# A change to a kernel

A Trainium2 kernel in raw Bass. Each change is traced through the code before it is run; then its result is given, and at the end why.

## The inputs

The reference program's inputs, by name, type and shape:

~~~text
x: float32 [6250, 128]
src: int32 [100000]
dst: int32 [100000]
edge_attr_128: float32 [100000, 128]
edge_type_16: int32 [100000]
edge_type_4: int32 [100000]
edge_weight: float32 [100000]
L0_gnn_Wq1: float32 [128, 128]
L0_gnn_bq1: float32 [128]
L0_gnn_Wk1: float32 [128, 128]
L0_gnn_bk1: float32 [128]
L0_gnn_Wv1: float32 [128, 128]
L0_gnn_bv1: float32 [128]
L0_gnn_We1: float32 [1, 128]
L0_gnn_Ws1: float32 [128, 128]
L0_gnn_bs1: float32 [128]
L0_gnn_Wq2: float32 [128, 128]
L0_gnn_bq2: float32 [128]
L0_gnn_Wk2: float32 [128, 128]
L0_gnn_bk2: float32 [128]
L0_gnn_Wv2: float32 [128, 128]
L0_gnn_bv2: float32 [128]
L0_gnn_We2: float32 [1, 128]
L0_gnn_Ws2: float32 [128, 128]
L0_gnn_bs2: float32 [128]
L1_gnn_W1: float32 [256, 256]
L1_gnn_b1: float32 [256]
L1_gnn_W2: float32 [256, 128]
L1_gnn_b2: float32 [128]
L1_gnn_ln_gamma: float32 [128]
L1_gnn_ln_beta: float32 [128]
L2_gnn_edge_embeddings: float32 [16, 32]
L2_gnn_basis_s: float32 [8, 288]
L2_gnn_coef_s: float32 [16, 8]
L2_gnn_b_s: float32 [16]
L2_gnn_basis_r: float32 [8, 288]
L2_gnn_coef_r: float32 [16, 8]
L2_gnn_b_r: float32 [16]
L3_gnn_W1: float32 [4, 128, 128]
L3_gnn_root1: float32 [128, 128]
L3_gnn_b1: float32 [128]
L3_gnn_W2: float32 [4, 128, 128]
L3_gnn_root2: float32 [128, 128]
L3_gnn_b2: float32 [128]
~~~

## The kernel

This version passes the check below. Parts that the changes do not touch are left out, as marked.

~~~python
from contextlib import ExitStack
import concourse.bass as bass
import numpy as np
from concourse import mybir
F32, BF16, I32 = mybir.dt.float32, mybir.dt.bfloat16, mybir.dt.int32
ALU, ACT, AX = mybir.AluOpType, mybir.ActivationFunctionType, mybir.AxisListType
P = 128
N, E, D = 6250, 100000, 128
H, C = 4, 32
R16, R4, RD, NBASIS = 16, 4, 32, 8
NW = -(-N // P)
NPAD = NW * P
# ... lines 13 to 15 left out
SLOTS = 2 * STEPS
SB = -(-SLOTS // P)
SP = SB * P
CB = 20
CP = CB // 2
NCH = -(-SLOTS // CB)
NCH += NCH % 2
NPAIR = NCH // 2
assert NCH * CB <= SP and CB % 4 == 0
TC = -(-NTP // P)
RP = 56
RC = 8
LAPS = -(-NTP // RP)
TILES = 2 * RP * LAPS
# ... lines 30 to 36 left out
QW = H * KC
ACCW = D + 2 * H
# ... lines 39 to 46 left out
        self.sem, self.base = sem, base
    def at(self, n):
        return self.base + n
def gnn_program(nc, a, out):
    ctx = ExitStack()
    signals = {}
    used = {}
    def signal(name):
        if name not in signals:
            signals[name] = Signal(ctx.enter_context(nc.semaphore(name)), 1 if name in FROM_ONE else 0)
        return signals[name]
    def stage_end(**counts):
        for name, n in counts.items():
            signals[name].base += n
    def dram(name, shape, dt):
        return nc.dram_tensor(name, shape, dt).ap()
    def chain(engine, sig, base=0):
        count = [0]
        def link(ins):
            count[0] += 1
            ins.then_inc(sig.sem, 1)
            engine.wait_ge(sig.sem, sig.at(base + count[0]))
        link.count = count
        return link
    kv_table = dram("kv_table", (NPAD, KVW), F32)
    v_steps = dram("v_steps", (P, NCH * CB * D), F32)
    skip_rows = dram("skip_rows", (P, NW * D), F32)
# ... lines 74 to 79 stand in the diff
        def sb(stack, name, shape, dt=F32):
            used[name] = used.get(name, 0) + 1
            return stack.enter_context(nc.sbuf_tensor(f"{name}_{used[name]}", shape, dt))
        def pb(stack, name, shape, dt=F32):
            used[name] = used.get(name, 0) + 1
            return stack.enter_context(nc.psum_tensor(f"{name}_{used[name]}", shape, dt))
        x = sb(ctx, "x", [P, NW * D])
        ident = sb(ctx, "ident", [P, P])
        iota_row = sb(ctx, "iota_row", [P, P])
        iota_col = sb(ctx, "iota_col", [P, 1])
        ones = sb(ctx, "ones", [P, P])
        window_of = sb(ctx, "window_of", [1, SP // 2], I32)
        pair_of = sb(ctx, "pair_of", [1, SP // 2], I32)
# ... lines 93 to 110 stand in the diff
                ones_b = sb(done, "ones_b", [P, P], BF16)
                steps_row = sb(done, "steps_row", [P, SP])
# ... lines 113 to 115 left out
                last_i = sb(done, "last_i", [P, TC], I32)
                lastw_i = sb(done, "lastw_i", [P, TC], I32)
                last = sb(done, "last", [P, TC])
# ... lines 119 to 128 left out
                tmp = sb(done, "tmp", [P, SP])
                src_t = sb(done, "src_t", [P, SP])
# ... lines 131 to 136 stand in the diff
                ext = sb(done, "ext", [P, 2])
                ext2 = sb(done, "ext2", [2, 1])
                ext_d = sb(done, "ext_d", [2, 2])
                ext_b = sb(done, "ext_b", [P, 4])
                ps_row = pb(done, "ps_row", [P, 1024])
                ps_t = pb(done, "ps_t", [P, 512])
                ps_e = pb(done, "ps_e", [P, 2 * 1024])
                loaded, gathered, chained, counted, turned, copied, stored, ext_s = (
# ... lines 145 to 150 left out
                to_turn = [(dl, dloc_e), (ew_t, ew_e), (et16_t, et16_e), (src_t, src_i)]
                half = SP // 2
                LAYOUT_T = 150
                with nc.Block() as block:
                    @block.sync
                    def _(sp):
                        for name in FROM_ONE:
                            sp.sem_inc(signal(name).sem, 1)
                        loads = [(x[:, :], a["x"]), (ident[:, :], a["c_ident"]), (iota_row[:, :], a["c_iota_row"]),
# ... lines 160 to 164 left out
                        for to, of in loads:
# ... lines 166 to 172 stand in the diff
                        link(dve.memset(ones[:, :], 1.0))
                        link(dve.memset(ones_b[:, :], 1.0))
                        dve.wait_ge(loaded.sem, 16 * 12)
                        link(dve.scalar_tensor_tensor(src4_tiles[:, :], src_tiles[:, :], float(R4), et4_tiles[:, :],
# ... lines 177 to 261 left out
                    def _(act_e):
                        for n, (_, to) in enumerate(to_turn):
                            act_e.wait_ge(turned.sem, n + 2)
                            at = n % 2 * 1024
                            act_e.copy(to[:, :].rearrange("e (p b) -> e b p", b=SB),
                                       ps_e[:, at:at + SP].rearrange("e (b p) -> e b p", b=SB)).then_inc(copied.sem, 1)
                    @block.gpsimd
                    def _(pool):
                        pool.wait_ge(idx_ready.sem, 1)
                        for b in range(SB):
                            at = bass.IndirectOffsetOnAxis(ap=tile_t_i[:, b:b + 1], axis=0)
                            pool.indirect_dma_start(pk[:, b, :, :].rearrange("p f e -> p (f e)"), None,
                                                    a["int_rows"], at).then_inc(gathered.sem, 16)
                            pool.indirect_dma_start(blocked(ew_t)[:, b, :], None, a["ew_rows"], at)\
                                .then_inc(gathered.sem, 16)
        def project(src, w_all, cols, load, n_loads, stores, window, group, n_links, first=None,
                    act_window=None, keep=None):
# ... lines 279 to 335 left out
                    def _(pool):
                        with pool.Fori(0, NG) as g:
                            pool.wait_ge(turned.sem, turned.at(g))
                            pool.tensor_copy(xg[:, :], src[:, bass.ds(g * (G * D), G * D)]).then_inc(got.sem, 1)
# ... lines 340 to 398 left out
                w_all = sb(done, "w_all", [P, 4 * D])
# ... lines 400 to 417 left out
                def first(dve, link):
                    link(dve.memset(kv_out[:, :], 0.0))
# ... lines 420 to 439 left out
        def conv_scores(qsplit, alpha):
            done = ExitStack()
            with done:
# ... lines 443 to 462 left out
                GQ = CB // 4
                with nc.Block() as block:
# ... lines 465 to 480 left out
                    def _(sp):
                        with sp.Fori(0, NPAIR) as i:
                            for k in range(2):
                                sp.wait_ge(gathered[k].sem, gathered[k].at((i + 1) * (16 * CB)))
                                sp.dma_start(v_steps.rearrange("p (s c) -> p s c", c=D)[:, bass.ds((i * 2 + k) * CB, CB), :],
                                             kv4[:, k, :, 0:D]).then_inc(spilled[k].sem, 16)
                                sp.wait_ge(spilled[k].sem, spilled[k].at((i + 1) * 16))
                                sp.sem_inc(values_out[k].sem, 1)
# ... lines 489 to 501 left out
                    def _(pe):
                        with pe.Fori(0, NPAIR) as i:
                            for k in range(2):
# ... lines 505 to 508 left out
                                for q in range(GQ):
# ... lines 510 to 514 left out
                                    for s in range(4):
                                        for part in range(3):
                                            last_mm = pe.matmul(ps4[:, (k * GQ + q) % 2, s, 0:QW], st4[:, k, q * 4 + s, :],
                                                                q_of(ws[(q * 4 + s) // 2], part), start=(part == 0), stop=(part == 2))
                                    last_mm.then_inc(qe_made.sem, 1)
                    @block.vector
                    def _(dve):
                        dve.memset(alpha[:, NCH * CB * H:], 0.0)
                        with dve.Fori(0, NPAIR) as i:
                            for k in range(2):
                                dve.wait_ge(dl_in[k].sem, dl_in[k].at((i + 1) * 16))
                                dve.wait_ge(qe_used.sem, qe_used.at(2 * GQ * i))
                                dve.tensor_scalar(st4[:, k].rearrange("p s e -> p (s e)"), dl3[:, k, :], iota_col[:, :],
                                                  None, ALU.is_equal).then_inc(st_made[k].sem, 1)
# ... lines 529 to 536 left out
                                                  prod3.rearrange("p s (h c) -> p s h c", h=H),
                                                  AX.X, ALU.add).then_inc(summed[k].sem, 1)
# ... lines 539 to 545 stand in the diff
            with done:
                a_t = sb(done, "a_t", [P, heads * SP])
                f_t = sb(done, "f_t", [P, lanes * SP])
# ... lines 549 to 567 left out
                with nc.Block() as block:
                    @block.tensor
                    def _(pe):
                        for h in range(heads):
# ... lines 572 to 576 left out
                            last_mm.then_inc(turned_in.sem, 1)
                        for back in range(2):
                            pe.wait_ge(ready.sem, ready.at(2 * back + 1))
                            pe.transpose(ps_c[0:lanes, 0:P], ends[:, :], ident[:, :])
                            pe.transpose(ps_c[0:lanes, P:2 * P], totals[:, :], ident[:, :]).then_inc(turned.sem, 1)
# ... lines 582 to 678 left out
                    def _(act_e):
                        act_e.wait_ge(ready.sem, ready.at(5))
                        for h in range(heads):
                            act_e.activation(a3[:, h, :], a3[:, h, :], ACT.Exp).then_inc(weighed.sem, 1)
                        for h in range(heads):
                            act_e.wait_ge(out_turned.sem, out_turned.at(h + 1))
                            act_e.copy(s3.rearrange("e (p b) h -> e b p h", b=SB)[:, :, :, h],
                                       ps_a[:, h % 2 * 1024:h % 2 * 1024 + SP].rearrange("e (b p) -> e b p", b=SB))\
# ... lines 687 to 702 stand in the diff
                    if ring:
                        engine.wait_ge(stepped.sem, stepped.at(i * (2 * CP) + n + 1))
                    elif n < 0:
                        engine.wait_ge(read[1].sem, read[1].at(i * CP))
                    else:
                        engine.wait_ge(read[n // CP].sem, read[n // CP].at(i * CP + n % CP + 1))
                def taken(n):
                    return stepped if ring else read[n // CP]
                with nc.Block() as block:
                    filled = fill(block, read)
                    @block.tensor
                    def _(pe):
# ... lines 715 to 721 stand in the diff
                                    if ring:
                                        _, ts = nc.values_load_multi_w_load_instructions(
                                            pair_of[0:1, bass.ds(i * (2 * CP) + n, CP)],
                                            engines=(mybir.EngineType.PE,), min_val=0, max_val=NTP)
                                        _, places = nc.values_load_multi_w_load_instructions(
                                            place_of[0:1, bass.ds(i * (2 * CP) + n, CP)],
# ... lines 728 to 757 stand in the diff
                        with dve.Fori(0, NPAIR) as i:
                            for n in range(2 * CP):
                                k, m = divmod(n, CP)
                                if m == 0:
# ... lines 762 to 777 stand in the diff
            with done:
                vb = sb(done, "vb", [P, 2 * CB * D])
                pv = sb(done, "pv", [P, 2 * CB * ACCW])
# ... lines 781 to 783 left out
                pv4 = pv[:, :].rearrange("p (k s c) -> p k s c", k=2, s=CB)
# ... lines 785 to 787 left out
                fetched = signal("cs_fetched")
                def fill(block, read):
                    @block.sync
                    def _(sp):
                        with sp.Fori(0, NPAIR) as i:
                            for k in range(2):
# ... lines 794 to 796 left out
                                if with_edges:
                                    sp.wait_ge(read[k].sem, read[k].at(i * CP))
                                    _, ts = nc.values_load_multi_w_load_instructions(
                                        pair_of[0:1, bass.ds((i * 2 + k) * CP, CP)],
                                        engines=(mybir.EngineType.SP,), min_val=0, max_val=NTP)
                                    for m in range(CP):
# ... lines 803 to 813 stand in the diff
                            for k in range(2):
                                pool.wait_ge(read[k].sem, read[k].at(i * CP))
                                pool.wait_ge(v_in[k].sem, v_in[k].at((i + 1) * 16))
                                chunk = bass.ds((i * 2 + k) * CB, CB)
                                for h in range(H):
                                    pool.tensor_tensor(pv4[:, k, :, h * C:(h + 1) * C], vb4[:, k, :, h * C:(h + 1) * C],
                                                       w3[:, chunk, h:h + 1].to_broadcast([P, CB, C]), ALU.mult)\
                                        .then_inc(pv_made[k].sem, 1)
                                pool.tensor_copy(pv4[:, k, :, D:D + H], w3[:, chunk, :]).then_inc(pv_made[k].sem, 1)
                                pool.tensor_tensor(pv4[:, k, :, D + H:ACCW], w3[:, chunk, :],
# ... lines 824 to 830 stand in the diff
                if with_edges:
                    stage_end(cs_e_in0=16 * CP * NPAIR, cs_e_in1=16 * CP * NPAIR)
        def conv_finish(acc, total, y, layer, residual):
            done = ExitStack()
            with done:
# ... lines 836 to 838 left out
                loaded, chained, stored = signal("cf_loaded"), signal("cf_chain"), signal("cf_stored")
# ... lines 840 to 844 left out
                with nc.Block() as block:
                    @block.sync
                    def _(sp):
                        sp.dma_start(we_b[:, :], a[f"L0_gnn_We{layer}"][0, :].partition_broadcast(P)).then_inc(loaded.sem, 16)
                        if total > ACCW:
                            sp.dma_start(agg_rows.rearrange("p (w c) -> p w c", w=NW), acc3[:, :, ACCW:total])\
                              .then_inc(stored.sem, 16)
                            sp.wait_ge(stored.sem, stored.at(16))
                    @block.vector
                    def _(dve):
# ... lines 855 to 858 left out
                        dve.wait_ge(loaded.sem, loaded.at(16))
# ... lines 860 to 920 left out
                    def _(dve):
                        link = chain(dve, chained)
                        norm_steps(dve, link, scratch, y, x, centred, squared)
                        counts["chain"] = link.count[0]
                    @block.scalar
                    def _(act_e):
                        norm_squares(act_e, scratch, y, centred, squared)
                stage_end(ln_chain=counts["chain"], ln_centred=NG, ln_squared=2 * NG)
        def mlp_layer():
            done = ExitStack()
            with done:
# ... lines 932 to 951 left out
                GD = G * D
                HALF = GD // 2
                LINKS = 16
                by_window = lambda t: t[:, :].unsqueeze(1).to_broadcast([P, G, D])
                with nc.Block() as block:
# ... lines 957 to 970 left out
                    def _(pool):
                        pool.wait_ge(loaded.sem, 16 * 8)
                        with pool.Fori(0, NG) as g:
                            pool.wait_ge(turned.sem, turned.at(g * 2))
                            pool.wait_ge(based.sem, based.at(g))
                            pool.tensor_copy(xg[:, 0:GD], x[:, bass.ds(g * GD, GD)]).then_inc(got_x.sem, 1)
                            pool.wait_ge(got_x.sem, got_x.at(g + 1))
                            pool.wait_ge(normed.sem, normed.at(g))
                            pool.tensor_tensor(grouped(base), xg[:, 0:GD].rearrange("p (g c) -> p g c", g=G),
                                               by_window(beta_b), ALU.add).then_inc(based.sem, 1)
# ... lines 981 to 1008 left out
                    def _(pe):
# ... lines 1010 to 1019 left out
                        def products(g, more):
                            pe.wait_ge(xt_ready.sem, xt_ready.at(g * 2 + 2))
                            pe.wait_ge(silued.sem, silued.at(g * 4))
                            for n in range(4):
# ... lines 1024 to 1029 left out
                                last_mm.then_inc(hidden.sem, 1)
# ... lines 1031 to 1033 left out
                            pe.wait_ge(added.sem, added.at(g))
                            for w in range(G):
                                for j in range(2):
                                    last_mm = pe.matmul(ps_y[:, w * D:(w + 1) * D], ht[:, j * GD + w * D:j * GD + (w + 1) * D],
                                                        w2[:, j * D:(j + 1) * D], start=(j == 0), stop=(j == 1))
                            last_mm.then_inc(made.sem, 1)
                            if more:
                                turn(g + 1, 1)
                        pe.wait_ge(loaded.sem, 16 * 8)
# ... lines 1043 to 1048 left out
                    def _(dve):
                        dve.wait_ge(loaded.sem, 16 * 8)
                        with dve.Fori(0, NG) as g:
                            link = chain(dve, chained, g * LINKS)
                            dve.wait_ge(made.sem, made.at(g + 1))
                            dve.tensor_tensor(grouped(y), ps_y[:, 0:GD].rearrange("p (g c) -> p g c", g=G),
                                              by_window(b2_b), ALU.add).then_inc(added.sem, 1)
                            dve.wait_ge(added.sem, added.at(g + 1))
# ... lines 1057 to 1063 left out
                                       g * 2 + 2)
                            assert link.count[0] == LINKS
# ... lines 1066 to 1072 stand in the diff
                coef = sb(done, "coef", [NBASIS, 2 * R16])
                emb = sb(done, "emb", [RD, R16])
                bias_b = sb(done, "bias_b", [P, 2 * R16])
                prod = sb(done, "prod", [RD, 2 * R16])
                ps_w = pb(done, "ps_w", [P, 512])
                ps_r = pb(done, "ps_r", [P, 512])
                loaded, made, chained = signal("rw_loaded"), signal("rw_made"), signal("rw_chain")
                IN = 2 * D + RD
                with nc.Block() as block:
# ... lines 1082 to 1087 stand in the diff
                                      (bias_b[:, n * R16:(n + 1) * R16], a[f"L2_gnn_b_{k}"].partition_broadcast(P))]
                        for to, of in loads:
# ... lines 1090 to 1096 stand in the diff
                                at = (2 * n + m) * R16
                                pe.matmul(ps_w[:, at:at + R16], basis[:, n * IN + m * D:n * IN + (m + 1) * D], c,
                                          start=True, stop=True)
                            last_mm = pe.matmul(ps_r[0:RD, n * R16:(n + 1) * R16], basis[:, n * IN + 2 * D:(n + 1) * IN], c,
                                                start=True, stop=True)
                        last_mm.then_inc(made.sem, 1)
# ... lines 1103 to 1106 left out
                    def _(dve):
                        link = chain(dve, chained)
                        dve.wait_ge(made.sem, 1)
                        link(dve.tensor_copy(wrel[:, :], ps_w[:, 0:4 * R16]))
                        for n in range(2):
                            link(dve.tensor_tensor(prod[:, n * R16:(n + 1) * R16], ps_r[0:RD, n * R16:(n + 1) * R16],
                                                   emb[:, :], ALU.mult))
                        dve.wait_ge(made.sem, 2)
                        link(dve.tensor_tensor(rel_b[:, :], ps_w[:, 256:256 + 2 * R16], bias_b[:, :], ALU.add))
        def relation_project(wrel, rel_b, dsplit, xnm):
            done = ExitStack()
            with done:
# ... lines 1119 to 1124 left out
                def window(dve, y, j):
# ... lines 1126 to 1128 left out
                def group(dve, g, link):
# ... lines 1130 to 1133 left out
                                            parts[:, :].rearrange("p (k g c) -> p g k c", k=3, g=G))
                def stores(g, lo, hi):
# ... lines 1136 to 1142 stand in the diff
                ROUNDS = TILES // (2 * CT)
                TB = 112
                assert TILES % (2 * CT) == 0 and TILES % TB == 0 and TILES // TB * P <= 1024
                idx = sb(done, "idx", [P, 2 * CT], I32)
# ... lines 1147 to 1154 left out
                idx_ready, de_made, chained, turned, copied, stored, back = (signal(n) for n in (
# ... lines 1156 to 1165 left out
                with nc.Block() as block:
                    @block.gpsimd
                    def _(pool):
# ... lines 1169 to 1179 left out
                        pool.wait_ge(stored.sem, 16)
# ... lines 1181 to 1186 left out
                    def _(sp):
                        with sp.Fori(0, NPAIR) as i:
                            for k in range(2):
                                sp.wait_ge(st_made[k].sem, st_made[k].at(i))
                                sp.dma_start(dl3[:, k, :], dloc_slots[0, bass.ds((i * 2 + k) * (CB * P), CB * P)]
                                             .partition_broadcast(P)).then_inc(dl_in[k].sem, 16)
                        sp.wait_ge(copied.sem, 1)
                        sp.dma_start(src_score_rows.rearrange("(b t) e -> t b e", t=TB),
                                     src_rows[:, :].rearrange("t (b e) -> t b e", e=P)).then_inc(stored.sem, 16)
                    @block.scalar
                    def _(act_e):
                        with act_e.Fori(0, ROUNDS) as i:
                            for k in range(2):
                                act_e.wait_ge(gathered[k].sem, gathered[k].at((i + 1) * (16 * CT)))
                                act_e.copy(src_scores[:, bass.ds((i * 2 + k) * CT, CT)], from_src[:, k * CT:(k + 1) * CT])\
                                    .then_inc(kept[k].sem, 1)
                        act_e.wait_ge(turned.sem, 1)
                        act_e.copy(src_rows[:, :], ps_r[0:TB, 0:TILES // TB * P]).then_inc(copied.sem, 1)
# ... lines 1205 to 1244 left out
        def relation_sums(acc, weight, typed):
            done = ExitStack()
            with done:
# ... lines 1248 to 1262 left out
                with nc.Block() as block:
# ... lines 1264 to 1295 left out
                    def _(dve):
# ... lines 1297 to 1313 left out
                        dve.tensor_copy(acc[:, :], ps_a[:, 0:NW * R16]).then_inc(done_all.sem, 1)
                        dve.wait_ge(done_all.sem, done_all.at(1))
        def relation_finish(acc, rel_b, xnm):
            done = ExitStack()
            with done:
# ... lines 1319 to 1327 left out
                with nc.Block() as block:
# ... lines 1329 to 1356 left out
                    def _(act_e):
                        act_e.wait_ge(exp_needed.sem, 1)
# ... lines 1359 to 1365 stand in the diff
                b_b = sb(done, "b_b", [P, D])
                y_out = sb(done, "y_out", [P, G * R4 * D])
                root = sb(done, "root", [P, G * D])
                def load(sp, sig):
# ... lines 1370 to 1375 stand in the diff
                def act_window(act_e, y, j):
                    return act_e.copy(grouped(y_out)[:, j, :], y[:, 0:R4 * D])
                def group(dve, g, link):
                    link(dve.tensor_copy(grouped_at(acc, g), grouped(root)))
# ... lines 1380 to 1388 stand in the diff
                rows_in = sb(done, "rows_in", [P, 2 * RP * D])
                idx_ready, issuing, pairs_in, stepped = (signal(n) for n in ("rg_idx", "issuing", "rg_pairs_in", "rg_stepped"))
# ... lines 1391 to 1393 left out
                def fill(block, read):
                    @block.gpsimd
                    def _(pool):
                        def once_round(i, again):
                            for c in range(RP // RC):
                                pair = i * RP + c * RC
                                if again:
                                    pool.wait_ge(stepped.sem, stepped.at(pair))
# ... lines 1402 to 1414 left out
                    def _(sp):
                        with sp.Fori(0, LAPS) as i:
                            for c in range(RP // RC):
                                sp.wait_ge(gathered[c].sem, gathered[c].at((i + 1) * (16 * 2 * RC)))
                                sp.sem_inc(pairs_in.sem, RC)
# ... lines 1420 to 1424 left out
        def on_vector(emit):
            sig = signal("ov_chain")
# ... lines 1427 to 1429 left out
                def _(dve):
                    link = chain(dve, sig)
                    emit(dve, link)
                    counts["n"] = link.count[0]
# ... lines 1434 to 1436 left out
        for layer in (1, 2):
            total = ACCW + (D if layer == 1 else 0)
            with ExitStack() as conv:
# ... lines 1440 to 1445 left out
                acc = sb(conv, "acc", [P, NW * total])
# ... lines 1447 to 1449 left out
                else:
                    y = sb(conv, "y", [P, NW * D])
                    conv_sums(acc, alpha, False, [(y[:, :], skip_rows), (x[:, :], a["x"])])
                    conv_finish(acc, total, y, layer, residual=True)
                    layer_norm(y)
        if STOP == "L0": return finish(nc, ctx, signal, x, out)
# ... lines 1456 to 1483 stand in the diff
def finish(nc, ctx, signal, x, out):
    stored = signal("out_stored")
    full = N // P
    with nc.Block() as block:
        @block.sync
        def _(sp):
            sp.dma_start(out[0:full * P, :].rearrange("(w p) c -> p w c", p=P),
                         x[:, 0:full * D].rearrange("p (w c) -> p w c", c=D)).then_inc(stored.sem, 16)
            sp.dma_start(out[full * P:N, :], x[0:N - full * P, full * D:(full + 1) * D]).then_inc(stored.sem, 16)
            sp.wait_ge(stored.sem, 32)
# ... lines 1494 to 1508 left out
            "after": by_tile(np.concatenate([dst[1:], outside]), NOWHERE), "src": by_tile(inputs["src"], 0),
# ... lines 1510 to 1518 left out
    last = np.zeros(TC * P, np.int32)
# ... lines 1520 to 1548 left out
~~~

## The check

Each version is built for the chip and then run in the instruction-level simulator with its race detector on. The run must end, and the outputs must be finite and agree with the reference within bounds. A version can fail by a data race, a semaphore race, a deadlock, NaN or inf, wrong values, a read of memory that it has not written, or a refusal by the build. The simulator fills memory that was never written with NaN and refuses most reads of bytes that still belong to an earlier tile. The race detector takes semaphore waits and drains, with what follows from them, as order. Queue order serves between TensorE's matmuls and transposes, except in the row-tile case below; on another engine it does not order a compute instruction's write after an earlier compute instruction's read, whatever the distance. It also counts as data races, when nothing orders them, two engines on one PSUM bank and 32-partition quadrant, reads included; two matmuls from different row tiles of one tiling mode into one bank and quadrant; and two Pool instructions in which different Q7 cores both read or both write the same 16 partitions, the cores being counted from each operand's start partition. A wait on an engine's compute instruction covers its earlier compute instructions. Most reads of SBUF or PSUM bytes last written under another tensor's name are refused, padding included.

## Change 1, to the kernel above

~~~diff
--- before.py
+++ after.py
@@ -74,6 +74,9 @@
     agg_rows = dram("agg_rows", (P, NW * D), F32)
     dloc_slots = dram("dloc_slots", (1, SP * P), BF16)
     score_table = dram("score_table", (NPAD, R16), F32)
+    type_rows = dram("type_rows", (2, P, SP), F32)
+    src16_idx = dram("src16_idx", (P, TILES), I32)
+    src4_idx = dram("src4_idx", (P, TILES), I32)
     src_score_rows = dram("src_score_rows", (TILES, P), F32)
     rel_table = dram("rel_table", (NPAD, R4 * D), F32)
     with ctx:
@@ -93,18 +96,14 @@
         place_of = sb(ctx, "place_of", [1, SP // 2], I32)
         dloc_e = sb(ctx, "dloc_e", [P, SP])
         ew_e = sb(ctx, "ew_e", [P, SP])
-        et16_e = sb(ctx, "et16_e", [P, SP])
         src_i = sb(ctx, "src_i", [P, SP], I32)
-        src16_tiles = sb(ctx, "src16_tiles", [P, TILES], I32)
         tile_t_i = sb(ctx, "tile_t_i", [P, SB], I32)
-        src4_tiles = sb(ctx, "src4_tiles", [P, TILES], I32)
         ewn_e = sb(ctx, "ewn_e", [P, SP])
         reset_t = sb(ctx, "reset_t", [P, SP])
         close_t = sb(ctx, "close_t", [P, SP])
         cumreset_t = sb(ctx, "cumreset_t", [P, SP])
         cumclose_t = sb(ctx, "cumclose_t", [P, SP])
         amask_t = sb(ctx, "amask_t", [P, SP])
-        et16_t = sb(ctx, "et16_t", [P, SP])
         def tables():
             done = ExitStack()
             with done:
@@ -131,6 +130,10 @@
                 dl_b = sb(done, "dl_b", [P, SP], BF16)
                 et16_tiles = sb(done, "et16_tiles", [P, TILES], I32)
                 src_tiles = sb(done, "src_tiles", [P, TILES], I32)
+                et16_e = sb(done, "et16_e", [P, SP])
+                et16_t = sb(done, "et16_t", [P, SP])
+                src16_tiles = sb(done, "src16_tiles", [P, TILES], I32)
+                src4_tiles = sb(done, "src4_tiles", [P, TILES], I32)
                 et4_tiles = sb(done, "et4_tiles", [P, TILES], I32)
                 place = sb(done, "place", [1, SP // 2])
                 lap = sb(done, "lap", [1, SP // 2])
@@ -166,7 +169,12 @@
                             sp.dma_start(to, of).then_inc(loaded.sem, 16)
                         sp.wait_ge(chained.sem, LAYOUT_T)
                         sp.dma_start(dloc_slots.rearrange("o (p e) -> (o p) e", p=P), dl_b[:, :]).then_inc(stored.sem, 16)
-                        sp.wait_ge(stored.sem, 16)
+                        sp.dma_start(src16_idx, src16_tiles[:, :]).then_inc(stored.sem, 16)
+                        sp.dma_start(src4_idx, src4_tiles[:, :]).then_inc(stored.sem, 16)
+                        sp.dma_start(type_rows[1], et16_t[:, :]).then_inc(stored.sem, 16)
+                        sp.wait_ge(copied.sem, len(to_turn))
+                        sp.dma_start(type_rows[0], et16_e[:, :]).then_inc(stored.sem, 16)
+                        sp.wait_ge(stored.sem, 16 * 5)
                     @block.vector
                     def _(dve):
                         link = chain(dve, chained)
@@ -539,7 +547,7 @@
                 stage_end(sc_idx=NCH, sc_gathered0=16 * CB * NPAIR, sc_gathered1=16 * CB * NPAIR, sc_ew_in=NCH,
                           sc_dl_in0=16 * NPAIR, sc_dl_in1=16 * NPAIR, sc_st0=NPAIR, sc_st1=NPAIR, sc_qe_made=NCH * GQ,
                           sc_qe_used=NCH * GQ, sc_summed0=NPAIR, sc_summed1=NPAIR, sc_out0=NPAIR, sc_out1=NPAIR, sc_spilled0=16 * NPAIR, sc_spilled1=16 * NPAIR)
-        def edge_softmax(score, lanes, more_t=None):
+        def edge_softmax(score, lanes, more_t=None, et16_t=None):
             done = ExitStack()
             by_relation = lanes == R16
             heads = 1 if by_relation else H
@@ -687,16 +695,28 @@
                                  .then_inc(out_copied.sem, 1)
                 stage_end(sm_turned_in=heads, sm_taken=heads, sm_chain=edge_softmax.linked, sm_turned=4,
                           sm_out_turned=heads, sm_out_copied=heads, sm_weighed=heads, sm_ready=5)
-        def aggregate(acc, width, rhs, fill, scale=None, extra=None, extra_width=0, clear=True, ring=None):
+        def aggregate(acc, width, rhs, fill, scale=None, extra=None, extra_width=0, clear=True, ring=None, shared=None):
             done = ExitStack()
             with done:
                 RING, AHEAD = 4, 3
+                total = width + extra_width
+                per_bank = min(512 // total, 3)
+                PLACES = (5, 10, 20)[per_bank - 1]
+                place_at = lambda n: n % PLACES // per_bank * 512 + n % PLACES % per_bank * total
+                OWN = (0, 3, 6, 9) if shared else tuple(range(CP))
+                given = [m for m in range(CP) if m not in OWN]
+                assert (2 * len(OWN)) % RING == 0 and (2 * CP) % PLACES == 0
+                lent = sb(done, "lent", [P, 2 * len(given) * 2 * P]) if given else None
+                lent5 = lent[:, :].rearrange("p (k m j n) -> p k m j n", k=2, m=len(given), j=2) if given else None
                 onehot = sb(done, "onehot", [P, RING * 2 * P])
-                ps_s = pb(done, "ps_s", [P, RING * 512])
+                ps_s = pb(done, "ps_s", [P, -(-PLACES // per_bank) * 512])
                 hot, added, cleared = signal("ag_hot"), signal("ag_added"), signal("ag_cleared")
                 read = (signal("ag_read0"), signal("ag_read1"))
-                total = width + extra_width
+                lent_ready = (signal("ag_lent0"), signal("ag_lent1"))
+                lent_chain = signal("ag_lent_chain")
                 one = lambda m, j: onehot[:, (m % RING * 2 + j) * P:(m % RING * 2 + j + 1) * P]
+                def step_of(q):
+                    return q // len(OWN) * CP + OWN[q % len(OWN)]
                 if ring:
                     ring_rows, pairs_in, stepped = ring
                 def wait_step(engine, i, n):
@@ -715,7 +735,6 @@
                         with pe.Fori(0, NPAIR) as i:
                             for n in range(2 * CP):
                                 k, m = divmod(n, CP)
-                                g = i * (2 * CP) + n
                                 if m == 0:
                                     for sig, per in filled:
                                         pe.wait_ge(sig[k].sem, sig[k].at((i + 1) * per))
@@ -728,30 +747,37 @@
                                             engines=(mybir.EngineType.PE,), min_val=0, max_val=RP - 1)
                                 if ring:
                                     pe.wait_ge(pairs_in.sem, pairs_in.at(ts[m] + 1))
-                                pe.wait_ge(hot.sem, hot.at(g + 1))
-                                pe.wait_ge(added.sem, added.at(i * (2 * CP) + max(n - RING + 1, 0)))
-                                to = ps_s[:, n % RING * 512:n % RING * 512 + total]
+                                if m in OWN:
+                                    q = k * len(OWN) + OWN.index(m)
+                                    pe.wait_ge(hot.sem, hot.at(i * (2 * len(OWN)) + q + 1))
+                                    hots = [one(q, j) for j in range(2)]
+                                else:
+                                    pe.wait_ge(lent_ready[k].sem, lent_ready[k].at(i + 1))
+                                    hots = [lent5[:, k, given.index(m), j, :] for j in range(2)]
+                                pe.wait_ge(added.sem, added.at(i * (2 * CP) + max(n - PLACES + 1, 0)))
+                                to = ps_s[:, place_at(n):place_at(n) + total]
                                 if extra:
                                     for j in range(2):
-                                        pe.matmul(to[:, width:total], one(n, j), extra(k, 2 * m + j),
+                                        pe.matmul(to[:, width:total], hots[j], extra(k, 2 * m + j),
                                                   start=(j == 0), stop=(j == 1))
                                 for j in range(2):
                                     rows = ring_rows(places[m], j) if ring else rhs(k, 2 * m + j)
-                                    last_mm = pe.matmul(to[:, 0:width], one(n, j), rows, start=(j == 0), stop=(j == 1))
+                                    last_mm = pe.matmul(to[:, 0:width], hots[j], rows, start=(j == 0), stop=(j == 1))
                                 last_mm.then_inc(taken(n).sem, 1)
                     @block.vector
                     def _(dve):
-                        def make_onehots(g, n):
+                        def make_onehots(i, q):
+                            n = q
                             for j in range(2):
-                                cell = bass.ds(g * 2 + j, 1)
+                                cell = bass.ds(i * (4 * CP) + step_of(q) * 2 + j, 1)
                                 if scale is None:
                                     last = dve.tensor_scalar(one(n, j), iota_row[:, :], dloc_e[:, cell], None, ALU.is_equal)
                                 else:
                                     last = dve.tensor_scalar(one(n, j), iota_row[:, :], dloc_e[:, cell], scale[:, cell],
                                                              ALU.is_equal, ALU.mult)
                             last.then_inc(hot.sem, 1)
-                        for n in range(AHEAD):
-                            make_onehots(n, n)
+                        for q in range(AHEAD):
+                            make_onehots(0, q)
                         if clear:
                             dve.memset(acc[:, :], 0.0).then_inc(cleared.sem, 1)
                             dve.wait_ge(cleared.sem, cleared.at(1))
@@ -762,16 +788,40 @@
                                     _, ws = nc.values_load_multi_w_load_instructions(
                                         window_of[0:1, bass.ds(i * (2 * CP) + n, CP)],
                                         engines=(mybir.EngineType.DVE,), min_val=0, max_val=NW - 1)
-                                wait_step(dve, i, n - 1)
-                                make_onehots(i * (2 * CP) + n + AHEAD, n + AHEAD)
+                                if m in OWN:
+                                    q = k * len(OWN) + OWN.index(m)
+                                    wait_step(dve, i, step_of(q - 1))
+                                    make_onehots(i, q + AHEAD)
                                 wait_step(dve, i, n)
                                 dve.wait_ge(added.sem, added.at(i * (2 * CP) + n))
                                 at = acc[:, bass.ds(ws[m] * total, total)]
-                                dve.tensor_tensor(at, at, ps_s[:, n % RING * 512:n % RING * 512 + total], ALU.add)\
+                                dve.tensor_tensor(at, at, ps_s[:, place_at(n):place_at(n) + total], ALU.add)\
                                    .then_inc(added.sem, 1)
+                    if shared:
+                        @block.scalar
+                        def _(act_e):
+                            first, last = shared
+                            first(act_e)
+                            with act_e.Fori(0, NPAIR) as i:
+                                for k in range(2):
+                                    act_e.wait_ge(read[k].sem, read[k].at(i * CP))
+                                    for m, step in enumerate(given):
+                                        for j in range(2):
+                                            cell = bass.ds(i * (4 * CP) + (k * CP + step) * 2 + j, 1)
+                                            ins = act_e.activation(lent5[:, k, m, j, :], iota_row[:, :], ACT.Abs,
+                                                                   scale=-1.0, bias=dloc_e[:, cell])
+                                    ins.then_inc(lent_chain.sem, 1)
+                                    act_e.wait_ge(lent_chain.sem, lent_chain.at(i * 2 + k + 1))
+                                    whole = lent5[:, k].rearrange("p m j n -> p (m j n)")
+                                    act_e.activation(whole, whole, ACT.Relu, scale=-1.0, bias=ones[:, 0:1])\
+                                         .then_inc(lent_ready[k].sem, 1)
+                            last(act_e)
                 steps = NCH * CP
+                hots_made = NCH * len(OWN) + AHEAD
+                if shared:
+                    stage_end(ag_lent0=NPAIR, ag_lent1=NPAIR, ag_lent_chain=NCH)
                 in_turn = 0 if ring else NPAIR * CP
-                stage_end(ag_hot=steps + AHEAD, ag_read0=in_turn, ag_read1=in_turn, ag_added=steps,
+                stage_end(ag_hot=hots_made, ag_read0=in_turn, ag_read1=in_turn, ag_added=steps,
                           ag_cleared=1 if clear else 0)
         def conv_sums(acc, weight, with_edges, fetch):
             done = ExitStack()
@@ -803,11 +853,6 @@
                                         sp.dma_start(eb4[:, k, 2 * m:2 * m + 2, :],
                                                      a["edge_attr"][bass.ds(ts[m] * (2 * P), 2 * P), :]
                                                      .rearrange("(j e) c -> e j c", j=2)).then_inc(e_in[k].sem, 16)
-                    @block.scalar
-                    def _(act_e):
-                        for to, of in fetch:
-                            act_e.dma_start(to, of).then_inc(fetched.sem, 16)
-                        act_e.wait_ge(fetched.sem, fetched.at(16 * len(fetch)))
                     @block.gpsimd
                     def _(pool):
                         with pool.Fori(0, NPAIR) as i:
@@ -824,7 +869,12 @@
                                                    ew_e[:, chunk].unsqueeze(2).to_broadcast([P, CB, H]), ALU.mult)\
                                     .then_inc(pv_made[k].sem, 1)
                     return [(pv_made, per_pv)] + ([(e_in, 16 * CP)] if with_edges else [])
-                aggregate(acc, ACCW, lambda k, s: pv4[:, k, s, :], fill,
+                def begin_fetch(act_e):
+                    for to, of in fetch:
+                        act_e.dma_start(to, of).then_inc(fetched.sem, 16)
+                def end_fetch(act_e):
+                    act_e.wait_ge(fetched.sem, fetched.at(16 * len(fetch)))
+                aggregate(acc, ACCW, lambda k, s: pv4[:, k, s, :], fill, shared=(begin_fetch, end_fetch),
                           extra=(lambda k, s: eb4[:, k, s, :]) if with_edges else None, extra_width=D if with_edges else 0)
                 stage_end(cs_v_in0=16 * NPAIR, cs_v_in1=16 * NPAIR, cs_pv_made0=per_pv * NPAIR,
                           cs_pv_made1=per_pv * NPAIR, cs_fetched=16 * len(fetch))
@@ -1066,7 +1116,7 @@
                 stage_end(ln_needed=2 * NG, ln_ready=2 * NG)
         def grouped_at(t, g):
             return t[:, bass.ds(g * (G * D), G * D)].rearrange("p (g c) -> p g c", g=G)
-        def relation_weights(wrel, rel_b):
+        def relation_weights(wrel, rel_b, tables_back):
             done = ExitStack()
             with done:
                 basis = sb(done, "basis", [NBASIS, 2 * (2 * D + RD)])
@@ -1082,6 +1132,7 @@
                     @block.sync
                     def _(sp):
                         loads = [(emb[:, :], a["edge_embeddings_t"])]
+                        loads += [(to[:, :], of) for to, of in tables_back]
                         for n, k in enumerate("sr"):
                             loads += [(basis[:, n * IN:(n + 1) * IN], a[f"L2_gnn_basis_{k}"]),
                                       (coef[:, n * R16:(n + 1) * R16], a[f"coef_{k}_t"]),
@@ -1090,7 +1141,7 @@
                             sp.dma_start(to, of).then_inc(loaded.sem, 16)
                     @block.tensor
                     def _(pe):
-                        pe.wait_ge(loaded.sem, 16 * 7)
+                        pe.wait_ge(loaded.sem, 16 * 10)
                         for n in range(2):
                             c = coef[:, n * R16:(n + 1) * R16]
                             for m in range(2):
@@ -1136,7 +1187,7 @@
                     return [(score_table.rearrange("(w p) c -> p w c", p=P)[:, bass.ds(g * G + lo, hi - lo), :],
                              grouped(s_out)[:, lo:hi, :])]
                 project(x, wrel, 4 * R16, lambda sp, sig: None, 0, stores, window, group, 5, keep=keep)
-        def relation_scores(dsplit, score, src_t, typed):
+        def relation_scores(dsplit, score, src_t, typed, src16_tiles, et16_e):
             done = ExitStack()
             with done:
                 CT = 28
@@ -1359,7 +1410,7 @@
                         act_e.activation(rel[:, :], rel[:, :], ACT.Exp).then_inc(exp_ready.sem, 1)
                         norm_squares(act_e, scratch, y, centred, squared)
                 stage_end(ln_centred=NG, ln_squared=2 * NG)
-        def rgcn_project(src, layer, acc):
+        def rgcn_project(src, layer, acc, src4_tiles):
             done = ExitStack()
             with done:
                 w_all = sb(done, "w_all", [P, (R4 + 1) * D])
@@ -1370,6 +1421,7 @@
                     for r in range(R4):
                         sp.dma_start(w_all[:, r * D:(r + 1) * D], a[f"L3_gnn_W{layer}"][r]).then_inc(sig.sem, 16)
                     sp.dma_start(w_all[:, R4 * D:], a[f"L3_gnn_root{layer}"]).then_inc(sig.sem, 16)
+                    sp.dma_start(src4_tiles[:, :], src4_idx).then_inc(sig.sem, 16)
                     sp.dma_start(b_b[:, :], a[f"L3_gnn_b{layer}"].partition_broadcast(P)).then_inc(sig.sem, 16)
                 def window(dve, y, j):
                     return dve.tensor_tensor(grouped(root)[:, j, :], y[:, R4 * D:], b_b[:, :], ALU.add)
@@ -1380,9 +1432,9 @@
                 def stores(g, lo, hi):
                     return [(rel_table.rearrange("(w p) c -> p w c", p=P)[:, bass.ds(g * G + lo, hi - lo), :],
                              grouped(y_out)[:, lo:hi, :])]
-                project(src, w_all, (R4 + 1) * D, load, R4 + 2, stores, window, group, 1,
+                project(src, w_all, (R4 + 1) * D, load, R4 + 3, stores, window, group, 1,
                         act_window=act_window)
-        def rgcn_sums(acc):
+        def rgcn_sums(acc, src4_tiles):
             done = ExitStack()
             with done:
                 idx = sb(done, "idx", [P, 2 * RP], I32)
@@ -1456,28 +1508,32 @@
         mlp_layer()
         with ExitStack() as rel:
             rel_b = sb(rel, "rel_b", [P, 2 * R16])
+            et16_e = sb(rel, "et16_e", [P, SP])
+            et16_t = sb(rel, "et16_t", [P, SP])
             xnm = sb(rel, "xnm", [P, NW * 2 * R16])
             score = sb(rel, "score", [P, SP])
             src_t = sb(rel, "src_t", [P, SP])
             acc = sb(rel, "acc", [P, NW * R16])
             typed = sb(rel, "typed", [P, SP * R16], BF16)
             with ExitStack() as scoring:
+                src16_tiles = sb(scoring, "src16_tiles", [P, TILES], I32)
                 wrel = sb(scoring, "wrel", [P, 4 * R16])
                 dsplit = sb(scoring, "dsplit", [P, NW * 3 * R16], BF16)
-                relation_weights(wrel, rel_b)
+                relation_weights(wrel, rel_b, ((src16_tiles, src16_idx), (et16_e, type_rows[0]), (et16_t, type_rows[1])))
                 relation_project(wrel, rel_b, dsplit, xnm)
-                relation_scores(dsplit, score, src_t, typed)
-            edge_softmax(score, R16, src_t)
+                relation_scores(dsplit, score, src_t, typed, src16_tiles, et16_e)
+            edge_softmax(score, R16, src_t, et16_t)
             relation_sums(acc, score, typed)
             relation_finish(acc, rel_b, xnm)
         with ExitStack() as rgcn:
+            src4_tiles = sb(rgcn, "src4_tiles", [P, TILES], I32)
             acc1 = sb(rgcn, "acc1", [P, NW * D])
             acc2 = sb(rgcn, "acc2", [P, NW * D])
-            rgcn_project(x, 1, acc1)
-            rgcn_sums(acc1)
+            rgcn_project(x, 1, acc1, src4_tiles)
+            rgcn_sums(acc1, src4_tiles)
             on_vector(lambda dve, link: link(dve.tensor_scalar(acc1[:, :], acc1[:, :], 0.0, None, ALU.max)))
-            rgcn_project(acc1, 2, acc2)
-            rgcn_sums(acc2)
+            rgcn_project(acc1, 2, acc2, src4_tiles)
+            rgcn_sums(acc2, src4_tiles)
             on_vector(lambda dve, link: link(dve.tensor_tensor(acc2[:, :], acc2[:, :], x[:, :], ALU.add)))
             layer_norm(acc2)
         finish(nc, ctx, signal, x, out)
~~~

### Trace

**Step 1. The hunks, in order.**
- DRAM: adds `type_rows`, `src16_idx`, `src4_idx`.
- Permanent SBUF: drops `et16_e`, `src16_tiles`, `src4_tiles`, `et16_t`; `tables` gets them locally.
- `tables`, sync: four more stores, a wait on `copied`, final `stored` wait 16 * 5.
- `edge_softmax`: new argument `et16_t`.
- `aggregate` set-up: `PLACES`, `per_bank`, `place_at`, `OWN`, `given`, `lent`; `ps_s` resized; new semaphores `ag_lent0/1`, `ag_lent_chain`.
- `aggregate`, TensorE: own or lent one-hots, `added` wait over `PLACES`, output at `place_at(n)`.
- `aggregate`, VectorE: one-hots for own steps only; the add reads `place_at(n)`.
- `aggregate`, ScalarE: new block with Abs and Relu; stage counts.
- `conv_sums`: the fetch block becomes `begin_fetch` and `end_fetch`.
- `relation_weights`: three reloads, wait 16 * 10.
- `relation_scores`, `rgcn_project`, `rgcn_sums`, main body: tiles passed in and reloaded.

**Step 2. Tables stores.** The five `stored` increments are dloc, src16, src4, `type_rows[1]` and `type_rows[0]`, which is 80 = 16 * 5. `et16_e` is written by the third ScalarE copy, and `copied` reaches 4 after all four, so the wait for `len(to_turn)` covers it. The link numbers that write `src16_tiles` and `et16_t` are in omitted lines. `src4_tiles` is an early link, well before 150.

**Step 3. Reloads: who writes these bytes under the new names?** `relation_weights` has 1 + 3 + 6 = 10 loads, matching 16 * 10. It fills `src16_tiles`, `et16_e` and `et16_t` before the later stages read them. `rgcn_project` loads four weights, root, `src4_tiles` and bias: 7 = R4 + 3. All three new names have a writer.

**Step 4. Space.** `lent` holds 2*6*2*128 = 3072 fp32, 12288 bytes per partition. E/128 gives at least 782 slots, so SP is at least 896; at least 391 pairs over RP = 56 give LAPS of at least 7 and TILES of at least 784. The four tiles removed free at least 2*896*4 + 2*784*4 = 13440 bytes during the convolution. That is a net saving there. `ps_s` takes 5 banks for 5 places, and ceil(20/3) = 7 banks for 20, out of 8; the PSUM tiles in omitted lines cannot be counted.

**Step 5. Own one-hots.** With `shared`, OWN = (0, 3, 6, 9), eight own steps per trip.
- q = 0: `step_of(-1)` = -10 + 9 = -1, so VectorE waits `read[1]` at `i*CP`, then makes q = 3 in slot 3, last used by q = -1.
- q = 4 (n = 10): the wait is for step 9; q = 7 is made in slot 3 again, last used by q = 3, which is step 9. The slot is free.
- q = 7 (n = 19): q = 10 maps to step 26, whose last cell is 40i + 53. On the last trip this is NCH*CB + 13.

Does that leave `dloc_e`? SP is at most 1024, since `ps_e[:, at:at + SP]` is stepped by 1024, so it is 896 or 1024. NCH*CB is a multiple of 40 and at most 880 or 1000, giving 893 or 1013, inside the row. `hot` rises 8 per trip plus 3 ahead, matching `NCH * len(OWN) + AHEAD`.

**Step 6. Lent one-hots.** ScalarE computes |dloc - iota|, then relu(1 - that), which is 1 on equality and 0 for other integers. Before rewriting half k it waits for `read[k].at(i * CP)`, so all earlier TensorE reads of that half are done. Relu follows a wait on `lent_chain` 2i + k + 1, whose increment sits on the last Abs and covers the earlier ones. `lent_ready[k]` is i + 1 when TensorE asks for i + 1. The removed fetch block's wait survives in `end_fetch`. No cycle shows here: ScalarE needs only the previous trip's steps.

**Step 7. PSUM places, layer 1.** There total = 136 + 128 = 264, `per_bank` = 1, PLACES = 5. Steps 0 to 4 use banks 0 to 4. TensorE at n = 5 waits for `added` of 20i + 1, so step 0 has been read before its bank is rewritten. At n = 19 the wait is 20i + 15, covering step 14. At n = 0 of a new trip it is 20i, all earlier adds. Each bank has one occupant, and this case is ordered.

**Step 8. PSUM places, layer 2.** `total = ACCW + (D if layer == 1 else 0)` gives 136, so `per_bank` = min(3, 3) = 3 and PLACES = 20. `place_at(0)` = 0, `place_at(1)` = 136, `place_at(2)` = 272, `place_at(3)` = 512. Steps 0, 1 and 2 share one 2 KiB bank, all four quadrants.

Can TensorE write step 1 while VectorE reads step 0? TensorE's waits at n = 1 are `lent_ready[0]` of i + 1, and `added.at(i * 20 + max(1 - 20 + 1, 0))`, which is 20i. On trip 0 that value is 0 and asks nothing. VectorE at n = 0 makes q = 3, waits for `read[0]` of 1, then runs `dve.tensor_tensor(at, at, ps_s[:, place_at(n):...])`. That wait orders the add after step 0 only. Neither `lent_ready`, which ScalarE makes without waiting for the add, nor the filled inputs follow from it.

So the read of columns 0 to 135 and the matmul into 136 to 271 are unordered. Disjoint columns do not help: the Trainium skill's PSUM page says engines collide by bank and quadrant, reads included, and that different addresses in one still collide. The old code placed each step at `n % RING * 512`, one bank each, so this hazard is new.

**Step 9. Middle, last and the ring.** Step 10 lies in bank 3 with 9 and 11; TensorE's `added` wait is still 20i, and the `hot` it waits for, made during the VectorE turn of step 3, does not follow the add of 9, so its write of 10 is unordered with the add of 9. At n = 19 the wait is 20i, while step 18 shares bank 6 with 19. In the ring call, rows of D columns give total 128, also `per_bank` = 3; TensorE waits `hot` for step n, made during the VectorE turn of step n - 3, which does not follow the add of n - 1. The same conflict stands there.

Accumulation bits are a separate question: each place's pair of matmuls opens with `start` and closes before the next begins, so one place's clear does not break another's sum.

**Step 10. Weighing.** Reloads, counts, bounds and one-hot slots close on printed lines. The layer 2 `aggregate` lets TensorE write a bank that VectorE is reading, with no wait on any schedule ordering the two. Layer 1 comes first in time and is sound, and nothing printed suggests a build refusal or a hang ahead of it. The forecast is a data race, by PSUM bank conflict.

Verdict before the run: it fails with a data race (chance of passing: 4 in 100).

### Result

The version failed with a data race.

~~~text
PsumBankConflict: PSUM bank conflict (core 0): DVE READ(ps_s_2) and the earlier PE WRITE(ps_s_2) both use PSUM bank 0, partitions 0-31, and nothing orders them: the earlier instruction is PE instruction #7432 and engine DVE is only synchronized with PE instructions through #7428.
Prior Instruction I-5222 :  PE Matmult out=[dt.float32@ps_s_2_set+272:[[3584, 128], [1, 136]]] in=[dt.float32@pv_2_set+680:[[5440, 128], [1, 136]], dt.float32@lent_2_set+384:[[3072, 128], [1, 128]]] start_tensor_calc=False stop_tensor_calc=True tile_size=(128, 128) tile_position=(0, 0)  update:S[ag_read0]++1
Current Instruction I-5447 : DVE TensorTensor out=[dt.float32@acc_2_set:R[DVE_tmp_5452][[6664, 128], [1, 136]]] in=[dt.float32@acc_2_set:R[DVE_tmp_5452][[6664, 128], [1, 136]], dt.float32@ps_s_2_set:[[3584, 128], [1, 136]]] op=AluOpType.add  update:S[ag_added]++1
~~~

## Trying a fix

Step 8 found this fault. The PE write to `ps_s_2` at +272 is `place_at(2)`, with one-hot `lent_2` +384 (step 2, j = 1). The DVE add reads step 0 at offset 0, in the same bank 0. DVE is synchronized only through #7428, not #7432.

~~~diff
--- before.py
+++ after.py
@@ -701,5 +701,5 @@
                 RING, AHEAD = 4, 3
                 total = width + extra_width
-                per_bank = min(512 // total, 3)
+                per_bank = 1
                 PLACES = (5, 10, 20)[per_bank - 1]
                 place_at = lambda n: n % PLACES // per_bank * 512 + n % PLACES % per_bank * total
~~~

Every `aggregate` call, the ring call included, now has 5 places in 5 separate banks. TensorE rewrites a bank only after `added` covers the step five before, as in layer 1. `ps_s` shrinks from 7 banks to 5, 20 steps divide by 5, and no semaphore count changes. The remaining risk is in the later stages, which the failure hid: the reloaded index and type tiles, and the ring call, rest partly on lines left out. Chance of passing: 89 in 100.

The patched version passed the check.

The run confirms the cure in the simulator; the patched version was not run on a chip. One bank per place orders each rewrite after the add five steps before, in layer 2 and in the ring call alike. Given up is the packing: 5 places instead of 20 in those calls, still one more than the kernel's four. Shared one-hots and reloads stay. No other printed place needs mending. The forecast's remark on later stages touches left-out lines.

## Why change 1 failed

The rule, stated by the check and by the Trainium skill's PSUM page, is bank and quadrant, not address. Before the change `n % RING * 512` gave each of the four places its own bank, and the `added` wait held TensorE off a bank until its last sum was read. A chip is exposed too: that page reports collisions at disjoint columns of a bank, with error 1004 and mostly wrong data in colliding reads, whenever the accesses overlap in time.

The trace in hindsight. Step 8 decided it, with the `added` wait that stays at 20i. It named the write of step 1 against the read of step 0; the run stopped on the write of step 2 against the same read, by the same missing wait. The name `ps_s_2` agrees with step 7, where layer 1, with one place to a bank, is ordered. Step 3 miscounts: it says three new names, while four tiles are reloaded (`src16_tiles`, `et16_e`, `et16_t`, `src4_tiles`), each with a writer. Step 2's link order and the ring call's width in step 9 rest on left-out lines. The ring conflict of step 9 was not shown by a run of its own; the patched version lacks it, since it gives each place its own bank there too. The PSUM space that step 4 left open sufficed: the build went through with seven banks, and the patched version asks for five.

To carry over. When a change packs several matmul outputs into one PSUM bank, check that each write is ordered against every access of another engine to that bank in the same quadrants, not only against the read of the place being reused.
